# A change to a kernel

A Trainium2 kernel in raw Bass. Each change is traced through the code before it is run; then its result is given, and at the end why.

## The kernel

This version passes the check below. Parts that the changes do not touch are left out, as marked.

~~~python
from contextlib import ExitStack
import numpy as np
import concourse.bass as bass
from concourse import mybir
F32 = mybir.dt.float32
BF16 = mybir.dt.bfloat16
U8 = mybir.dt.uint8
U32 = mybir.dt.uint32
I32 = mybir.dt.int32
ALU = mybir.AluOpType
ACT = mybir.ActivationFunctionType
AX = mybir.AxisListType.X
P = 128
B, S, D = 2, 1024, 256
T = B * S // P
TB = S // P
J = 77
DC = D // P
# ... lines 19 to 52 left out
class Scope:
    def __init__(self, k, ctx, name):
        self.k, self.nc, self.ctx, self.name = k, k.nc, ctx, name
    def sb(self, name, shape, dt=F32):
        return self.ctx.enter_context(self.nc.sbuf_tensor(f"{self.name}_{name}", shape, dt))
    def pair(self, name, shape, dt=F32):
        return [self.sb(f"{name}{u}", shape, dt) for u in range(2)]
    def bank(self, name, width=512):
        return self.ctx.enter_context(self.nc.psum_tensor(f"{self.name}_{name}_bank", [P, width], F32))
# ... lines 62 to 65 left out
    def lasting_sems(self, name, n=2):
        return [self.k.ctx.enter_context(self.nc.semaphore(f"{self.name}_{name}{u}")) for u in range(n)]
# ... lines 68 to 106 left out
    def __init__(self, name, heads, nslot, w, parts, scale, blocks=None, mask=None):
        self.name, self.heads, self.nslot, self.w, self.parts, self.scale = name, heads, nslot, w, parts, scale
# ... lines 109 to 119 left out
class Folded:
    def __init__(self, nc, a):
        self.nrow = B * a.hj + D
        self.fold = nc.dram_tensor(f"{a.name}_dram_fold", (P, a.heads, B, DC, J), F32, kind="Internal").ap()
# ... lines 124 to 126 left out
def fold_contexts(nc, k, s, block, jobs, direct=None):
# ... lines 128 to 150 left out
    heads = [(j, h) for j in tensors for h in range(j.a.heads)]
# ... lines 152 to 319 left out
def load_x(nc, k, block, after=None):
# ... lines 321 to 325 left out
def attention(nc, k, a, d):
# ... lines 327 to 330 left out
    with ExitStack() as ctx:
        if first:
            k.folded[a.name] = Folded(nc, a)
            fold = Scope(k, ctx, a.name).sb("fold", [P, a.heads, B, DC, J])
# ... lines 335 to 341 left out
        before, k.uncombined = k.uncombined, None
# ... lines 343 to 349 left out
        if not first:
            fold = s.sb("fold", [P, a.heads, B, DC, J])
        vw = s.sb("vw", [P, B, nch, D])
        c3 = s.sb("c3", [3, B * a.hj + D], BF16)
        src = k.folded[a.name]
        fold_in, vw_in, c3_in = s.sem("foldin"), s.sem("vwin"), s.sem("c3in")
        xn, xn_t = s.pair("xn", [P, D]), s.pair("xnt", [P, DC, P])
        probs, probs_t = s.pair("probs", [P, a.hj]), s.pair("probst", [P, nch, P])
        mx, total, inv = s.pair("mx", [P, a.heads]), s.pair("total", [P, a.heads]), s.pair("inv", [P, a.heads])
        turned_ps, out_ps = s.bank("turned"), s.bank("out")
        score_ps = [s.bank(f"score{g}") for g in range(3)]
        pt_ps = [s.bank(f"pt{g}") for g in range(3)]
        quads = [range(q, min(q + 4, nch)) for q in range(0, nch, 4)]
        if a.mask:
            masked = s.sb("masked", [P, 6 * J])
            drop = s.pair("drop", [P, J], U8)
# ... lines 366 to 372 left out
        copied = s.steps("copied")
        scored = s.steps("scored", *(f"g{g}" for g in range(ngr)))
        masking = s.steps("masking", *(("mul", "add") if a.mask == "keys" else (f"g{g}" for g in range(ngr))))
        maxed = s.steps("maxed", *(f"g{g}" for g in range(ngr)))
        exped = s.steps("exped", *(f"g{g}" for g in range(ngr)))
# ... lines 378 to 382 left out
        if ahead:
# ... lines 384 to 388 left out
            routed, logged = s.steps("routed"), s.steps("logged")
        if before:
            K = before.m.top
# ... lines 392 to 401 left out
        with nc.Block() as block:
# ... lines 403 to 426 left out
            def _(dve):
# ... lines 428 to 482 left out
                def maxima(t, u):
                    dve.wait_ge(exped.sem, exped.at(t - 2, exped.names[-1]))
                    for g, (h0, h1) in enumerate(a.groups):
# ... lines 486 to 489 left out
                        nc.vector.tensor_reduce(mx[u][:, h0:h1], score_ps[g][:, 0:(h1 - h0) * J].rearrange("p (h j) -> p h j", j=J),
                                                AX, ALU.max, negate=True).then_inc(maxed.sem, 1)
                def scale(t, u):
                    dve.wait_ge(exped.sem, exped.at(t, exped.names[-1]))
# ... lines 494 to 496 left out
                    nc.vector.tensor_tensor(p3, p3, inv[u][:, :].unsqueeze(2).broadcast_to([P, a.heads, J]), ALU.mult).then_inc(scaled.sem, 1)
                def add(t, u):
                    dve.wait_ge(mixed.sem, mixed.at(t, "mixed"))
                    nc.vector.tensor_tensor(row(k.x, t), row(k.x, t), out_ps[:, 0:D], ALU.add).then_inc(added.sem, 1)
# ... lines 501 to 520 left out
                def log(t, u):
# ... lines 522 to 525 left out
                    if ahead.m.cap is None:
                        nc.vector.tensor_tensor(row(ahead.logits, t), out_ps[:, D:D + e], ahead.bias[:, :], ALU.add).then_inc(logged.sem, 1)
                    else:
                        stand_alone(dve, dve_waited)
                        nc.vector.tensor_copy(row(ahead.logits, t), out_ps[:, D:D + e]).then_inc(logged.sem, 1)
# ... lines 531 to 568 left out
            def _(act):
                for st in (copied, exped, p_copied):
                    act.sem_inc(st.sem, 2 * st.n)
                def copy_x(t, u):
                    act.wait_ge(turned.sem, turned.at(t, "turned"))
                    act.wait_ge(scored.sem, scored.at(t - 2, scored.names[-1]))
                    nc.scalar.copy(xn_t[u][:, :, :], turned_ps[:, 0:D].rearrange("p (c n) -> p c n", c=DC)).then_inc(copied.sem, 1)
                def exp(t, u):
                    act.wait_ge(p_turned.sem, p_turned.at(t - 2, p_turned.names[-1]))
                    for g, (h0, h1) in enumerate(a.groups):
                        act.wait_ge(maxed.sem, maxed.at(t, f"g{g}"))
# ... lines 580 to 582 left out
                        last.then_inc(exped.sem, 1)
# ... lines 584 to 598 left out
                def recopy(t, u):
# ... lines 600 to 602 left out
                    if ahead.m is M0:
                        nc.scalar.copy(ahead.xn_t[:, :, bass.ts(t, P)], x_t)
# ... lines 605 to 611 left out
            def _(pe):
                for st in (turned, scored, p_turned, mixed):
                    pe.sem_inc(st.sem, 2 * st.n)
                def turn(t, u):
                    pe.wait_ge(normed.sem, normed.at(t, "normed"))
                    pe.wait_ge(copied.sem, copied.at(t - 1, "copied"))
# ... lines 618 to 622 left out
                def return_x(t, u):
                    pe.wait_ge(renormed.sem, renormed.at(t, "xm"))
                    pe.wait_ge(copied.sem, last_but(copied, t, 5, "copied"))
# ... lines 626 to 629 left out
                def route_x(t, u):
# ... lines 631 to 634 left out
                    pe.wait_ge(logged.sem, logged.at(t - 1, "logged"))
                    for c in range(DC):
                        last = nc.tensor.matmul(out_ps[:, D:D + ahead.m.e], xm_t[u][:, c, :], ahead.wr[:, c, :], start=c == 0, stop=c == DC - 1)
                    last.then_inc(routed.sem, 1)
                def score(t, u):
                    pe.wait_ge(copied.sem, copied.at(t, "copied"))
                    b = t // TB
                    if isinstance(t, int) and t == 0:
                        pe.wait_ge(c3_in, 16)
                        if not first:
                            pe.wait_ge(fold_in, 16)
                    for g, (h0, h1) in enumerate(a.groups):
                        width = (h1 - h0) * J
                        pe.wait_ge(exped.sem, exped.at(t - 1, f"g{g}"))
                        nc.tensor.matmul(score_ps[g][:, 0:width], k.ones3[:, :], c3[:, bass.ds(b * a.hj + h0 * J, width)],
                                         start=True, stop=False, skip_group_check=True)
                        for c in range(DC):
                            hs = [h for h in range(h0, h1) if c in a.blocks[h]]
                            if hs:
                                last = nc.tensor.matmul(score_ps[g][:, (hs[0] - h0) * J:(hs[-1] + 1 - h0) * J].rearrange("p (h j) -> p h j", j=J),
                                                        xn_t[u][:, c, :], fold[:, hs[0]:hs[-1] + 1, bass.ds(b, 1), c, :].rearrange("p h o j -> p h (o j)"),
                                                        start=False, stop=True, skip_group_check=True)
                        last.then_inc(scored.sem, 1)
# ... lines 658 to 666 left out
                def mix(t, u):
                    b = t // TB
# ... lines 669 to 671 left out
                    if ahead and (not isinstance(t, int) or t >= 4):
                        pe.wait_ge(logged.sem, logged.at(t - 4, "logged"))
                    nc.tensor.matmul(out_ps[:, 0:D], k.ones3[:, :], c3[:, B * a.hj:], start=True, stop=False)
                    for q, cs in enumerate(quads):
                        pe.wait_ge(p_copied.sem, p_copied.at(t, f"q{q}"))
                        for c in cs:
                            n = a.chunks[c][1]
                            last = nc.tensor.matmul(out_ps[:, 0:D], probs_t[u][0:n, c, :],
# ... lines 680 to 682 left out
                if ahead:
                    for st in (returned, routed):
                        pe.sem_inc(st.sem, 2 * st.n)
                    pipeline(pe, T, *later((3, turn_p), (0, turn), (3, mix), (1, score), (5, return_x), (6, route_x)))
                else:
                    pipeline(pe, T, *later((3, turn_p), (3, mix), (1, score), (0, turn)))
# ... lines 689 to 701 left out
PROB_CHUNKS = [(c, min(P, 16 * J - c)) for c in range(0, 16 * J, P)]
HEADS_OF = [(c0 // J, (c0 + n - 1) // J + 1) for c0, n in PROB_CHUNKS]
HEAD_GROUPS = [(0, 6), (6, 12), (12, 16)]
QUADS = [range(0, 4), range(4, 8), range(8, 10)]
LH_OUT = 16 * 17
def low_rank_attention(nc, k, name, d):
    m, md = k.experts_after[name]
    E, K = m.e, m.top
# ... lines 710 to 712 left out
    with ExitStack() as ctx:
        old, old_runs = begin_stage(k)
        s = Scope(k, ctx, name)
        fold, values = s.sb("fold", [P, 16, B, J]), s.sb("values", [P, B, len(PROB_CHUNKS), 51])
        drop, masked = s.sb("drop", [P, T, J], U8), s.sb("masked", [P, 6 * J])
        c3, none3, bo3 = s.sb("c3", [3, 16 * B * J], BF16), s.sb("none3", [3, LH_OUT], BF16), s.sb("bo3", [3, D], BF16)
# ... lines 719 to 726 left out
        before16, sofar = s.sb("before16", [P, P], BF16), s.pair("sofar", [P, E])
        xn, xn_t = s.pair("xn", [P, D]), s.pair("xnt", [P, DC, P])
        probs, probs_t = s.pair("probs", [P, HJ]), s.pair("probst", [P, len(PROB_CHUNKS), P])
        mx, inv, o, o_t = s.pair("mx", [P, 16]), s.pair("inv", [P, 16]), s.pair("o", [P, D]), s.pair("ot", [P, DC, P])
        st6, mv, ve, rstd = s.pair("st", [P, 6]), s.pair("mv", [P, 2]), s.pair("ve", [P, 1]), s.pair("rstd", [P, 1])
        idx, idxf = s.pair("idx", [P, 8], U32), s.pair("idxf", [P, K])
        onehot, picked = s.pair("onehot", [P, K, E]), s.sb("picked", [P, K, E])
        chosen = s.pair("chosen", [P, E], BF16)
        slotf, over = s.sb("slotf", [P, K]), s.sb("over", [P, K])
        shifted, exped_top, sum_top, inv_top, kept = (s.sb(n, [P, T, K]) for n in ("shifted", "expedtop", "sumtop", "invtop", "kept"))
        turned_ps, out_ps = s.bank("turned"), s.bank("out")
        score_ps = [s.bank(f"score{g}") for g in range(3)]
# ... lines 739 to 745 left out
        normed, turned, copied, scored = s.sem("normed"), s.sem("turned"), s.sem("copied"), s.sem("scored")
        masking, maxed, exped = s.sem("masking"), s.sem("maxed"), s.sem("exped")
        p_turned, p_copied, valued, inverted, unloaded = s.sem("pturned"), s.sem("pcopied"), s.sem("valued"), s.sem("inverted"), s.sem("unloaded")
        o_turned, o_copied, y_made, added = s.sem("oturned"), s.sem("ocopied"), s.sem("ymade"), s.sem("added")
        restat, powered, renormed, returned, recopied = (s.sem(n) for n in ("restat", "powered", "renormed", "returned", "recopied"))
        routed, logged, ranked, summed, counted, picking, placed = (s.sem(n) for n in ("routed", "logged", "ranked", "summed", "counted", "picking", "placed"))
# ... lines 752 to 757 stand in the diff
            @block.sync
            def _(sp):
                for n0, n1 in old_runs:
                    sp.sem_clear(range(n0, n1))
                sp.dma_start(wk[:, :, :], d["wk"]).then_inc(loaded, 16)
# ... lines 763 to 770 left out
                sp.dma_start(drop[:, :, :], d["mask"].rearrange("(t p) j -> p t j", p=P)).then_inc(mask_in, 16)
# ... lines 772 to 777 left out
                sp.dma_start(c3[:, :], parts_dram.rearrange("i h n -> i (h n)")).then_inc(parts_in, 16)
                sp.dma_start(bo3[:, :], bo_dram).then_inc(parts_in, 16)
            @block.gpsimd
            def _(pool):
# ... lines 782 to 789 left out
                def power(t):
                    pool.wait_ge(restat, 3 * (t + 1))
                    nc.gpsimd.tensor_tensor(rstd[t % 2][:, :], ve[t % 2][:, :], k.minus_half[:, 0:1], ALU.pow).then_inc(powered, 1)
                def scatter(t):
                    pool.wait_ge(placed, t + 1)
                    for i in range(K):
# ... lines 796 to 806 stand in the diff
                nc.vector.memset(none3[:, :], 0.0)
                nc.vector.tensor_copy(before16[:, :], k.before[:, :])
                nc.vector.memset(sofar[0][:, :], 0.0).then_inc(rows_copied, 1)
                dve.wait_ge(rows_made, 1)
                nc.vector.tensor_copy(crow[0][:, :], out_ps[0:16, 0:B * J]).then_inc(rows_copied, 1)
                step = 0
# ... lines 813 to 824 left out
                nc.vector.tensor_tensor(brow[0][:, :], bo[:, :], out_ps[0:1, D:2 * D], ALU.add).then_inc(rows_copied, 1)
# ... lines 826 to 841 left out
                nc.vector.tensor_copy(k.mean[:, :], k.mv[:, :, 0]).then_inc(chain, 1)
                dve.wait_ge(chain, T + 3)
                dve.wait_ge(rooted, 1)
                dve.wait_ge(mask_in, 16)
                def norm(t):
                    if t >= 2:
# ... lines 848 to 863 stand in the diff
                    nc.vector.reciprocal(inv[t % 2][:, :], o_ps[:, :, 16]).then_inc(inverted, 1)
                    dve.wait_ge(inverted, T + t + 1)
                    if t >= 2:
                        dve.wait_ge(o_turned, t - 1)
                    nc.vector.tensor_tensor(o[t % 2][:, :].rearrange("p (h e) -> p h e", e=16), o_ps[:, :, 0:16],
                                            inv[t % 2][:, :].unsqueeze(2).broadcast_to([P, 16, 16]), ALU.mult).then_inc(unloaded, 1)
# ... lines 870 to 884 left out
                def log(t):
                    dve.wait_ge(routed, t + 1)
                    nc.vector.tensor_copy(ahead.logits[:, t, :], out_ps[:, LH_OUT:LH_OUT + E]).then_inc(logged, 1)
                def rank(t):
                    n = 5 * t
                    dve.wait_ge(logged, t + 1)
# ... lines 891 to 896 left out
                    nc.vector.tensor_tensor(onehot[t % 2][:, :, :], k.iota[:, 0:E].unsqueeze(1).broadcast_to([P, K, E]),
                                            idxf[t % 2][:, :].unsqueeze(2).broadcast_to([P, K, E]), ALU.is_equal).then_inc(ranked, 1)
                    dve.wait_ge(ranked, n + 4)
                    if t >= 1:
                        dve.wait_ge(counted, t)
                        dve.wait_ge(summed, t)
# ... lines 903 to 913 stand in the diff
                    nc.vector.tensor_scalar(over[:, :], ahead.pos[:, t, :], float(m.cap), NOWHERE, ALU.is_ge, ALU.mult).then_inc(picking, 1)
                    nc.vector.scalar_tensor_tensor(slotf[:, :], idxf[t % 2][:, :], float(m.stride), ahead.pos[:, t, :],
                                                   ALU.mult, ALU.add).then_inc(picking, 1)
# ... lines 917 to 938 stand in the diff
                nc.vector.tensor_scalar(kept[:, :, :], ahead.pos[:, :, :], float(m.cap), None, ALU.is_lt).then_inc(chain, 1)
                dve.wait_ge(exped, NG * T + 1)
                nc.vector.tensor_reduce(sum_top[:, :, 0], exped_top[:, :, :], AX, ALU.add).then_inc(chain, 1)
                dve.wait_ge(chain, T + 6)
                nc.vector.reciprocal(inv_top[:, :, 0], sum_top[:, :, 0]).then_inc(chain, 1)
                nc.vector.tensor_tensor(exped_top[:, :, :], exped_top[:, :, :], kept[:, :, :], ALU.mult).then_inc(chain, 1)
                dve.wait_ge(chain, T + 8)
                nc.vector.tensor_tensor(ahead.weights[:, :, :], exped_top[:, :, :], inv_top[:, :, 0:1].broadcast_to([P, T, K]), ALU.mult).then_inc(chain, 1)
                dve.wait_ge(chain, T + 9)
            @block.scalar
            def _(act):
# ... lines 950 to 952 left out
                for i in range(8):
                    act.wait_ge(kt_made, i + 1)
                    nc.scalar.activation(kt[:, i, :], score_ps[i % 3][:, 0:B * J], ACT.Identity, bias=bks[:, i:i + 1], scale=1 / 8).then_inc(kt_copied, 1)
                for h in range(16):
                    act.wait_ge(fold_made, h + 1)
                    nc.scalar.copy(fold[:, h, :, :].rearrange("p b j -> p (b j)"), pt_ps[h % 3][:, 0:B * J]).then_inc(fold_copied, 1)
                def copy_x(t):
                    act.wait_ge(turned, t + 1)
                    if t >= 2:
                        act.wait_ge(scored, NG * (t - 1))
                    nc.scalar.copy(xn_t[t % 2][:, :, :], turned_ps[:, 0:D].rearrange("p (c n) -> p c n", c=DC)).then_inc(copied, 1)
                def exp(t):
                    if t >= 2:
                        act.wait_ge(p_turned, 3 * (t - 1))
                    for g, (h0, h1) in enumerate(HEAD_GROUPS):
                        act.wait_ge(maxed, NG * t + g + 1)
                        for h in range(h0, h1):
                            last = nc.scalar.activation(probs[t % 2][:, h * J:(h + 1) * J], score_ps[g][:, (h - h0) * J:(h - h0 + 1) * J], ACT.Exp,
                                                        bias=mx[t % 2][:, h:h + 1])
                        last.then_inc(exped, 1)
# ... lines 973 to 989 left out
                def recopy(t):
                    act.wait_ge(returned, t + 1)
                    nc.scalar.copy(ahead.xn_t[:, :, t * P:(t + 1) * P], turned_ps[:, 0:D].rearrange("p (c n) -> p c n", c=DC)).then_inc(recopied, 1)
# ... lines 993 to 1004 left out
                nc.scalar.activation(exped_top[:, :, :], shifted[:, :, :], ACT.Exp).then_inc(exped, 1)
            @block.tensor
            def _(pe):
                pe.wait_ge(loaded, 64)
                for i in range(8):
# ... lines 1010 to 1012 left out
                    nc.tensor.matmul(score_ps[i % 3][:, 0:B * J], wk[r0:r0 + 32, c, :], k.ctx_t[r0:r0 + 32, c, :], start=True, stop=True).then_inc(kt_made, 1)
                pe.wait_ge(kt_copied, 8)
                for i in range(8):
                    last = nc.tensor.matmul(out_ps[0:16, 0:B * J], bq[:, i, :], kt[:, i, :], start=i == 0, stop=i == 7)
# ... lines 1017 to 1024 left out
                for i in range(8):
                    last = nc.tensor.matmul(out_ps[0:1, D:2 * D], bv[:, i:i + 1], wo[:, i, :], start=i == 0, stop=i == 7)
# ... lines 1027 to 1036 left out
                def turn(t):
                    pe.wait_ge(normed, t + 1)
                    if t >= 6:
                        pe.wait_ge(recopied, t - 5)
                    elif t >= 5:
                        pe.wait_ge(o_copied, t - 4)
                    elif t >= 1:
                        pe.wait_ge(copied, t)
# ... lines 1045 to 1064 stand in the diff
                        if t >= 1:
                            pe.wait_ge(p_copied, 3 * (t - 1) + q + 1)
                        if q == 2 and t >= 2:
                            pe.wait_ge(added, t - 1)
                        for c in cs:
                            c0, n = PROB_CHUNKS[c]
                            last = nc.tensor.transpose(pt_ps[q][0:n, (c - cs[0]) * P:(c - cs[0] + 1) * P], probs[t % 2][:, c0:c0 + n], k.ident[:, :])
                        last.then_inc(p_turned, 1)
                def value(t):
                    b = t // TB
                    if t >= 1:
# ... lines 1076 to 1083 stand in the diff
                        for c in cs:
                            (c0, n), (h0, h1) = PROB_CHUNKS[c], HEADS_OF[c]
                            last = nc.tensor.matmul(out_ps[:, 17 * h0:17 * h1], probs_t[t % 2][0:n, c, :], values[0:n, b, c, 0:17 * (h1 - h0)],
                                                    start=False, stop=True, skip_group_check=True)
                    last.then_inc(valued, 1)
                def turn_o(t):
                    pe.wait_ge(unloaded, t + 1)
                    pe.wait_ge(copied, min(t + 4, T - 1) + 1)
# ... lines 1092 to 1096 left out
                def project(t):
                    pe.wait_ge(o_copied, t + 1)
                    pe.wait_ge(p_copied, 3 * min(t + 1, T - 1) + 3)
                    if t >= 1:
                        pe.wait_ge(added, t)
                    nc.tensor.matmul(pt_ps[2][:, D:2 * D], k.ones3[:, :], bo3[:, :], start=True, stop=False)
                    for c in range(DC):
                        last = nc.tensor.matmul(pt_ps[2][:, D:2 * D], o_t[t % 2][:, c, :], wp[:, c, :], start=False, stop=c == DC - 1)
                    last.then_inc(y_made, 1)
# ... lines 1106 to 1109 left out
                        pe.wait_ge(recopied, t)
                    for c in range(DC):
                        last = nc.tensor.transpose(turned_ps[:, c * P:(c + 1) * P], ahead.rows[t % R][:, c * P:(c + 1) * P], k.ident[:, :])
                    last.then_inc(returned, 1)
                def count(t):
# ... lines 1115 to 1127 stand in the diff
                    if t >= 1:
                        pe.wait_ge(logged, t)
                    for c in range(DC):
                        last = nc.tensor.matmul(out_ps[:, LH_OUT:LH_OUT + E], ahead.xn_t[:, c, t * P:(t + 1) * P], ahead.wr[:, c, :],
                                                start=c == 0, stop=c == DC - 1, skip_group_check=True)
                    last.then_inc(routed, 1)
                for step in range(T + 8):
                    if step < T:
                        turn(step)
                    if 0 <= step - 3 < T:
                        turn_p(step - 3)
                    if 0 <= step - 4 < T:
# ... lines 1140 to 1155 stand in the diff
    E, K, G = m.e, m.top, m.group
    groups = T // G
    F = m.hidden
    HC, HP = 2, F // 2
    N = G * P
    with ExitStack() as ctx:
        s = Scope(k, ctx, m.name + "r")
        lg, pr = r.ahead.logits, s.sb("pr", [P, G, E])
        mx, tot, inv = s.sb("mx", [P, G]), s.sb("tot", [P, G]), s.sb("inv", [P, G])
        top, idx, idxf = s.sb("top", [P, G, 8]), s.sb("idx", [P, G, 8], U32), s.sb("idxf", [P, G, K])
        onehot, picked = s.sb("onehot", [P, G, K, E]), s.sb("picked", [P, G, K, E])
        mask, cum = s.pair("mask", [P, G, E]), s.pair("cum", [P, G + 1, E])
        pos, over, kept, slotf = (s.sb(n, [P, G, K]) for n in ("pos", "over", "kept", "slotf"))
        tsum, tmax, tinv, wk = s.sb("tsum", [P, G]), s.sb("tmax", [P, G]), s.sb("tinv", [P, G]), s.sb("wk", [P, G, K])
        y_ps, pos_ps = [s.bank("y0"), s.bank("y1")], s.bank("pos")
# ... lines 1171 to 1179 left out
        shifted, exped = s.steps("shifted", "max", "sub"), s.steps("exped")
        ranked = s.steps("ranked", "sum", "inv", "prob", "top", "idx", "idxf", "onehot", "mask", *(f"cum{j}" for j in range(G)))
        counted = s.steps("counted")
        placed = s.steps("placed", "picked", "pos", "tsum", "tmax", "tinv", "wk", "kept", "over", "slotf", "slot", "rows", "slots", "weights")
        gu_made, gated, hidden, y_made, added = (s.steps(n) for n in ("gumade", "gated", "hidden", "ymade", "added"))
        def per_e(ap):
            return ap.rearrange("p g k -> p (g k)").unsqueeze(2).broadcast_to([P, G * K, E])
        with nc.Block() as block:
            @block.sync
            def _(sp):
# ... lines 1190 to 1194 left out
                if m is not M0:
                    for e in range(E):
                        sp.dma_start(r.w2[:, e, :, :], d["w2"][e].rearrange("(c p) f -> p c f", p=P)).then_inc(r.w_in, 16)
            @block.gpsimd
            def _(pool):
# ... lines 1200 to 1202 left out
                def scatter(c, u):
                    pool.wait_ge(placed.sem, placed.at(c, "rows"))
                    stand_alone(pool, pool_waited)
                    for j in range(G):
                        for i in range(K):
                            nc.gpsimd.indirect_dma_start(r.xbuf[:, :], bass.IndirectOffsetOnAxis(slot[u][:, j, i:i + 1], 0), xs[u][:, j, :], None,
                                                         bounds_check=m.rows - 1, oob_is_err=False).then_inc(scattered[u], 16)
                pipeline(pool, groups, (0, scatter))
# ... lines 1211 to 1213 left out
            def _(dve):
                for st in (shifted, ranked, placed, hidden, added):
# ... lines 1216 to 1218 left out
                def rank(c, u):
# ... lines 1220 to 1222 left out
                    nc.vector.tensor_reduce(mx[:, :], lgc, AX, ALU.max).then_inc(shifted.sem, 1)
                    dve.wait_ge(shifted.sem, shifted.at(c, "max"))
                    nc.vector.tensor_tensor(lgc, lgc, mx[:, :].unsqueeze(2).broadcast_to([P, G, E]), ALU.subtract).then_inc(shifted.sem, 1)
                    dve.wait_ge(exped.sem, exped.at(c, "exped"))
                    nc.vector.tensor_reduce(tot[:, :], pr[:, :, :], AX, ALU.add).then_inc(ranked.sem, 1)
# ... lines 1228 to 1230 left out
                    nc.vector.tensor_tensor(pr[:, :, :], pr[:, :, :], inv[:, :].unsqueeze(2).broadcast_to([P, G, E]), ALU.mult).then_inc(ranked.sem, 1)
# ... lines 1232 to 1244 left out
                    nc.vector.tensor_tensor(onehot[:, :, :, :].rearrange("p g k e -> p (g k) e"),
                                            r.iota[:, 0:E].unsqueeze(1).broadcast_to([P, G * K, E]), per_e(idxf[:, :, :]), ALU.is_equal).then_inc(ranked.sem, 1)
                    done("onehot")
                    nc.vector.tensor_reduce(mask[u][:, :, :], onehot[:, :, :, :].rearrange("p g k e -> p g e k"), AX, ALU.add).then_inc(ranked.sem, 1)
                    done("mask")
                    dve.wait_ge(counted.sem, counted.at(c - 1, "counted"))
# ... lines 1251 to 1254 left out
                def place(c, u):
                    def done(name):
                        dve.wait_ge(placed.sem, placed.at(c, name))
                    dve.wait_ge(counted.sem, counted.at(c, "counted"))
                    for j in range(G):
                        last = nc.vector.tensor_tensor(picked[:, j, :, :], onehot[:, j, :, :],
                                                       pos_ps[:, j * E:(j + 1) * E].unsqueeze(1).broadcast_to([P, K, E]), ALU.mult)
                    last.then_inc(placed.sem, 1)
                    done("picked")
                    nc.vector.tensor_reduce(pos[:, :, :].rearrange("p g k -> p (g k)"), picked[:, :, :, :].rearrange("p g k e -> p (g k) e"),
                                            AX, ALU.add).then_inc(placed.sem, 1)
                    nc.vector.tensor_reduce(tsum[:, :], top[:, :, 0:K], AX, ALU.add).then_inc(placed.sem, 1)
                    done("tsum")
                    nc.vector.tensor_scalar(tmax[:, :], tsum[:, :], TOP_EPS, None, ALU.max).then_inc(placed.sem, 1)
                    done("tmax")
                    nc.vector.reciprocal(tinv[:, :], tmax[:, :]).then_inc(placed.sem, 1)
                    done("tinv")
                    nc.vector.tensor_tensor(wk[:, :, :], top[:, :, 0:K], tinv[:, :].unsqueeze(2).broadcast_to([P, G, K]), ALU.mult).then_inc(placed.sem, 1)
                    cap = float(m.cap or B * S + 1)
                    nc.vector.tensor_scalar(kept[:, :, :], pos[:, :, :], cap, None, ALU.is_lt).then_inc(placed.sem, 1)
                    nc.vector.tensor_scalar(over[:, :, :], pos[:, :, :], cap, NOWHERE, ALU.is_ge, ALU.mult).then_inc(placed.sem, 1)
                    done("over")
                    nc.vector.scalar_tensor_tensor(slotf[:, :, :], idxf[:, :, :], float(m.stride), pos[:, :, :],
                                                   ALU.mult, ALU.add).then_inc(placed.sem, 1)
                    done("slotf")
                    if m.cap is None:
                        nc.vector.tensor_copy(r.idxf[:, bass.ts(c, G), :], idxf[:, :, :]).then_inc(placed.sem, 1)
                        nc.vector.tensor_copy(r.pos[:, bass.ts(c, G), :], pos[:, :, :]).then_inc(placed.sem, 2)
                    else:
                        reuse(dve, scattered, c, u, G * K)
                        nc.vector.tensor_tensor(slot[u][:, :, :], slotf[:, :, :], over[:, :, :], ALU.add).then_inc(placed.sem, 1)
                        for j in range(G):
                            last = nc.vector.tensor_scalar(xs[u][:, j, :], row(k.x, c * G + j), col(k.mean, c * G + j), col(k.rstd, c * G + j),
                                                           ALU.subtract, ALU.mult)
                        last.then_inc(placed.sem, 1)
                        done("slot")
                        nc.vector.tensor_copy(r.slots[:, bass.ts(c, G), :], slot[u][:, :, :]).then_inc(placed.sem, 1)
                    nc.vector.tensor_tensor(r.weights[:, bass.ts(c, G), :], wk[:, :, :], kept[:, :, :], ALU.mult).then_inc(placed.sem, 1)
# ... lines 1293 to 1303 left out
                if shared:
                    pipeline(dve, groups, (0, rank), (0, place), (1, hide), (1, add), peel=2)
                else:
                    pipeline(dve, groups, (0, rank), (0, place), peel=2)
                dve.wait_ge(placed.sem, placed.at(groups - 1, "weights"))
            @block.scalar
            def _(act):
                for st in (exped, gated):
                    act.sem_inc(st.sem, 2 * st.n)
                def exp(c, u):
                    act.wait_ge(shifted.sem, shifted.at(c, "sub"))
                    act.wait_ge(ranked.sem, ranked.at(c - 1, "idx"))
                    nc.scalar.activation(pr[:, :, :], lg[:, bass.ts(c, G), :], ACT.Exp).then_inc(exped.sem, 1)
# ... lines 1317 to 1322 left out
            def _(pe):
# ... lines 1324 to 1333 left out
                def count(c, u):
                    pe.wait_ge(ranked.sem, ranked.at(c, f"cum{G - 1}"))
                    pe.wait_ge(placed.sem, placed.at(c - 1, "picked"))
                    nc.tensor.matmul(pos_ps[:, 0:G * E], r.before[:, :], mask[u][:, :, :].rearrange("p g e -> p (g e)"), start=True, stop=False)
                    nc.tensor.matmul(pos_ps[:, 0:G * E], r.ones[:, :], cum[u][:, 0:G, :].rearrange("p g e -> p (g e)"), start=False, stop=True).then_inc(counted.sem, 1)
# ... lines 1339 to 1350 left out
                else:
                    pipeline(pe, groups, (0, count))
                    if m.cap is None:
                        pe.wait_ge(placed.sem, placed.at(groups - 1, "picked"))
                        nc.tensor.matmul(pos_ps[:, 0:E], r.ones[:, :], cum[groups % 2][:, 0, :], start=True, stop=True).then_inc(r.totals, 1)
# ... lines 1356 to 1358 left out
def lay_out_slots(nc, k, m, r, pos_ps, scattered):
    E, K = m.e, m.top
    with ExitStack() as ctx:
# ... lines 1362 to 1365 left out
        onehot = s.sb("onehot", [P, T * K, E])
# ... lines 1367 to 1369 left out
        chain, normed, copied = s.sem("chain"), s.steps("normed"), s.steps("copied")
        with nc.Block() as block:
            @block.vector
            def _(dve):
# ... lines 1374 to 1401 left out
                def prepare(t, u):
# ... lines 1403 to 1405 left out
                    nc.vector.tensor_copy(slot[u][:, :], row(r.slots, t)).then_inc(copied.sem, 1)
                pipeline(dve, T, (0, prepare), peel=2)
            @block.gpsimd
            def _(pool):
                pool.wait_ge(r.zeroed, 16 * r.nzero)
                def scatter(t, u):
                    pool.wait_ge(normed.sem, normed.at(t, "normed"))
                    pool.wait_ge(copied.sem, copied.at(t, "copied"))
                    stand_alone(pool, pool_waited)
                    for i in range(K):
                        nc.gpsimd.indirect_dma_start(r.xbuf[:, :], bass.IndirectOffsetOnAxis(slot[u][:, i:i + 1], 0), xs[u][:, :], None,
                                                     bounds_check=m.rows - 1, oob_is_err=False).then_inc(scattered[u], 16)
# ... lines 1418 to 1420 left out
def narrow_experts(nc, k, m, d, r):
# ... lines 1422 to 1424 left out
    NX, NG, ND = 4, 4, 6
    with ExitStack() as ctx:
# ... lines 1427 to 1444 left out
        turned, copied, gu_made = s.sem("turned"), s.sem("copied"), s.sem("gumade")
# ... lines 1446 to 1616 left out
def wide_experts(nc, k, m, d, r):
    HC, R = m.hidden // P, m.tile
    with ExitStack() as ctx:
# ... lines 1620 to 1626 left out
        turned, copied, w1_copied = s.steps("turned"), s.steps("copied"), s.steps("w1copied")
# ... lines 1628 to 1656 left out
                    pe.wait_ge(copied.sem, copied.at(t - 2, "copied"))
# ... lines 1658 to 1661 left out
                    pe.wait_ge(copied.sem, copied.at(t, "copied"))
# ... lines 1663 to 1715 left out
def combine(nc, k, m, r, jobs):
    K = m.top
    G = 8 // K
    with ExitStack() as ctx:
# ... lines 1720 to 1724 left out
        copied = s.steps("copied")
# ... lines 1726 to 1730 left out
                    pool.wait_ge(copied.sem, copied.at(g, "copied"))
# ... lines 1732 to 1785 left out
        r.iota, r.before, r.ones = k.iota, k.before, k.ones
# ... lines 1787 to 1812 left out
LH, LD = 8, 64
# ... lines 1814 to 1823 left out
    here, before = t + (t // TB + 1), t + t // TB
# ... lines 1825 to 1827 left out
def local_attention(nc, k, d, l, y_in, y_out, lo):
    with ExitStack() as ctx:
# ... lines 1830 to 1838 left out
        mx, nb, total, inv = s.pair("mx", [P, LH]), s.pair("nb", [P, LH]), s.pair("total", [P, LH]), s.pair("inv", [P, LH])
        probs, probs_t = s.pair("probs", [P, LH, 2 * P]), s.pair("probst", [P, LH, 2, P])
        o, o_t = s.pair("o", [P, INNER]), s.pair("ot", [P, 4, P])
        score_ps = [s.bank(f"score{j}") for j in range(4)]
        q_ps, k_ps, v_ps, c_ps = s.bank("q"), s.bank("k"), s.bank("v"), s.bank("c")
        loaded, ready, h_in = s.sem("loaded"), s.sem("ready"), s.sems("hin")
        turned, copied = s.steps("turned"), s.steps("copied")
# ... lines 1846 to 1850 left out
        scored = s.steps("scored", *"0123")
        maxed = s.steps("maxed", *(f"{w}{j}" for j in range(4) for w in ("max", "bias")))
        exped = s.steps("exped", *"0123")
# ... lines 1854 to 1857 left out
        with nc.Block() as block:
# ... lines 1859 to 1987 left out
            def _(pe):
# ... lines 1989 to 1998 left out
                def project(t, u):
                    pe.wait_ge(copied.sem, copied.at(t, "copied"))
                    for i, ps in enumerate((q_ps, k_ps, v_ps)):
                        if i < 2:
                            pe.wait_ge(qk_copied.sem, qk_copied.at(t - 1, "qk"[i]))
                        else:
                            pe.wait_ge(added.sem, added.at(t - 2, "added"))
                        for c in range(DC):
                            last = nc.tensor.matmul(ps[:, :], h_t[u][:, c, :], wqkv[:, c, i * INNER:(i + 1) * INNER],
                                                    start=c == 0, stop=c == DC - 1)
                        last.then_inc(projected.sem, 1)
# ... lines 2010 to 2017 left out
                def score(t, u):
                    pe.wait_ge(qk_copied.sem, qk_copied.at(t, "k"))
                    first = 1 - (t % TB + (TB - 1)) // TB
                    for j in range(4):
                        pe.wait_ge(p_copied.sem, p_copied.at(t - 1, f"{j}"))
                        nc.tensor.matmul(score_ps[j][:, :], lo.ident16[:, :], lo.shut[:, bass.ts(first, 1), :].rearrange("p o n -> p (o n)"),
                                         start=True, stop=False, skip_group_check=True)
                    for j0 in (0, 2):
                        for i in range(2):
                            for j in (j0, j0 + 1):
                                hh = SCORE_BANKS[j][i]
                                p0 = LD * (hh % 2)
                                for w, kt in enumerate((k_t[1 - u], k_t[u])):
                                    c0 = i * 2 * P + w * P
                                    last = nc.tensor.matmul(score_ps[j][:, c0:c0 + P], q_t[u][p0:p0 + LD, hh // 2, :], kt[p0:p0 + LD, hh // 2, :],
                                                            start=False, stop=True, skip_group_check=True)
                                if i == 1:
                                    last.then_inc(scored.sem, 1)
# ... lines 2036 to 2045 left out
                    pe.wait_ge(copied.sem, copied.at(t + 1, "copied") if not isinstance(t, int) or t + 1 < T else copied.at(t, "copied"))
# ... lines 2047 to 2065 left out
def local_feed_forward(nc, k, d, l, y_in, y_out, lo):
    with ExitStack() as ctx:
# ... lines 2068 to 2083 left out
        powered, turned, copied = s.steps("powered"), s.steps("turned"), s.steps("copied")
# ... lines 2085 to 2214 left out
                    pe.wait_ge(copied.sem, copied.at(t - 2, "copied"))
# ... lines 2216 to 2221 left out
                        pe.wait_ge(copied.sem, copied.at(4 * g + 3, "copied"))
# ... lines 2223 to 2328 left out
    before, here = np.where(i > j, SHUT, 0.0), np.where(i < j, SHUT, 0.0)
# ... lines 2330 to 2344 left out
        k.ones3 = s.sb("ones3", [3, P], BF16)
        k.ctx_t = s.sb("ctxt", [P, DC, B * J])
        k.folded = {}
        k.iota, k.before, k.ones = s.sb("iota", [P, 64]), s.sb("before", [P, P]), s.sb("ones", [P, P])
# ... lines 2349 to 2417 left out
def context_rows(ctx):
    out = np.zeros((P, B, len(PROB_CHUNKS), 3, 17), ctx.dtype)
    heads = ctx.reshape(B, J, 16, 16)
# ... lines 2421 to 2505 left out
~~~

## The check

Each version is built for the chip and then run in the instruction-level simulator with its race detector on. The run must end, and the outputs must be finite and agree with the reference within bounds. A version can fail by a data race, a semaphore race, a deadlock, NaN or inf, wrong values, a read of memory that it has not written, or a refusal by the build. The simulator fills memory that was never written with NaN and refuses most reads of bytes that still belong to an earlier tile. The race detector takes semaphore waits and drains, with what follows from them, as order. Queue order serves between TensorE's matmuls and transposes, except in the row-tile case below; on another engine it does not order a compute instruction's write after an earlier compute instruction's read, whatever the distance. It also counts as data races, when nothing orders them, two engines on one PSUM bank and 32-partition quadrant, reads included; two matmuls from different row tiles of one tiling mode into one bank and quadrant; and two Pool instructions in which different Q7 cores both read or both write the same 16 partitions, the cores being counted from each operand's start partition. A wait on an engine's compute instruction covers its earlier compute instructions. Most reads of SBUF or PSUM bytes last written under another tensor's name are refused, padding included.

## Change 1, to the kernel above

~~~diff
--- before.py
+++ after.py
@@ -752,6 +752,7 @@
         parts_dram = nc.dram_tensor(f"{name}_dram_parts", (3, 16, B * J), BF16, kind="Internal").ap()
         bo_dram = nc.dram_tensor(f"{name}_dram_bo", (3, D), BF16, kind="Internal").ap()
         NG = 3
+        pos_ps = score_ps[2][:, 448:448 + E]
         def heads(ps, h0, h1):
             return ps[:, 0:(h1 - h0) * J].rearrange("p (h j) -> p h j", j=J)
         with nc.Block() as block:
@@ -796,11 +797,11 @@
                         nc.gpsimd.indirect_dma_start(k.slot_buffers[m.name][0][:, :], bass.IndirectOffsetOnAxis(ahead.slots[:, t, i:i + 1], 0),
                                                      ahead.rows[t % R][:, :], None,
                                                      bounds_check=m.rows - 1, oob_is_err=False).then_inc(ahead.scattered[t % R], 16)
-                for step in range(4, T + 8):
+                for step in range(4, T + 9):
                     if 0 <= step - 4 < T:
                         power(step - 4)
-                    if 0 <= step - 7 < T:
-                        scatter(step - 7)
+                    if 0 <= step - 8 < T:
+                        scatter(step - 8)
             @block.vector
             def _(dve):
                 nc.vector.memset(masked[:, :], MASKED).then_inc(chain, 1)
@@ -848,16 +849,15 @@
                         dve.wait_ge(turned, t - 1)
                     nc.vector.tensor_scalar(xn[t % 2][:, :], k.x[:, t, :], k.mean[:, t:t + 1], k.rstd[:, t:t + 1],
                                             ALU.subtract, ALU.mult).then_inc(normed, 1)
-                def mask_and_max(t):
-                    for g, (h0, h1) in enumerate(HEAD_GROUPS):
-                        dve.wait_ge(scored, NG * t + g + 1)
-                        nc.vector.copy_predicated(heads(score_ps[g], h0, h1), drop[:, t, :].unsqueeze(1).broadcast_to([P, h1 - h0, J]),
-                                                  masked[:, 0:(h1 - h0) * J].rearrange("p (h j) -> p h j", j=J)).then_inc(masking, 1)
+                def mask_and_max(t, g):
+                    h0, h1 = HEAD_GROUPS[g]
+                    dve.wait_ge(scored, NG * t + g + 1)
+                    nc.vector.copy_predicated(heads(score_ps[g], h0, h1), drop[:, t, :].unsqueeze(1).broadcast_to([P, h1 - h0, J]),
+                                              masked[:, 0:(h1 - h0) * J].rearrange("p (h j) -> p h j", j=J)).then_inc(masking, 1)
                     if t >= 2:
                         dve.wait_ge(exped, NG * (t - 1))
-                    for g, (h0, h1) in enumerate(HEAD_GROUPS):
-                        dve.wait_ge(masking, NG * t + g + 1)
-                        nc.vector.tensor_reduce(mx[t % 2][:, h0:h1], heads(score_ps[g], h0, h1), AX, ALU.max, negate=True).then_inc(maxed, 1)
+                    dve.wait_ge(masking, NG * t + g + 1)
+                    nc.vector.tensor_reduce(mx[t % 2][:, h0:h1], heads(score_ps[g], h0, h1), AX, ALU.max, negate=True).then_inc(maxed, 1)
                 def unload(t):
                     o_ps = out_ps[:, 0:LH_OUT].rearrange("p (h e) -> p h e", e=17)
                     dve.wait_ge(valued, t + 1)
@@ -903,11 +903,11 @@
                     nc.vector.tensor_reduce(chosen[t % 2][:, :], onehot[t % 2][:, :, :].rearrange("p k e -> p e k"), AX, ALU.max).then_inc(ranked, 1)
                     dve.wait_ge(ranked, n + 5)
                     nc.vector.tensor_tensor(sofar[1 - t % 2][:, :], sofar[t % 2][:, :], chosen[t % 2][:, :], ALU.add).then_inc(summed, 1)
+                def pick(t):
+                    dve.wait_ge(counted, t + 1)
+                    nc.vector.tensor_tensor(picked[:, :, :], onehot[t % 2][:, :, :], pos_ps.unsqueeze(1).broadcast_to([P, K, E]), ALU.mult).then_inc(picking, 1)
                 def place(t):
                     n = 4 * t
-                    dve.wait_ge(counted, t + 1)
-                    nc.vector.tensor_tensor(picked[:, :, :], onehot[t % 2][:, :, :],
-                                            out_ps[:, LH_OUT + E:LH_OUT + 2 * E].unsqueeze(1).broadcast_to([P, K, E]), ALU.mult).then_inc(picking, 1)
                     dve.wait_ge(picking, n + 1)
                     nc.vector.tensor_reduce(ahead.pos[:, t, :], picked[:, :, :], AX, ALU.add).then_inc(picking, 1)
                     dve.wait_ge(picking, n + 2)
@@ -917,22 +917,26 @@
                     dve.wait_ge(picking, n + 4)
                     nc.vector.tensor_tensor(ahead.slots[:, t, :], slotf[:, :], over[:, :], ALU.add).then_inc(placed, 1)
                 norm(0)
-                for step in range(T + 8):
+                for step in range(T + 9):
                     if 0 <= step - 2 < T:
-                        mask_and_max(step - 2)
+                        mask_and_max(step - 2, 0)
+                        mask_and_max(step - 2, 1)
+                    if 0 <= step - 8 < T:
+                        pick(step - 8)
+                    if 0 <= step - 2 < T:
+                        mask_and_max(step - 2, 2)
                     if step + 1 < T:
                         norm(step + 1)
                     if 0 <= step - 5 < T:
                         renorm(step - 5)
+                    if 0 <= step - 8 < T:
+                        place(step - 8)
                     if 0 <= step - 3 < T:
                         unload(step - 3)
                     if 0 <= step - 4 < T:
                         add(step - 4)
                     if 0 <= step - 6 < T:
                         log(step - 6)
-                    if 0 <= step - 7 < T:
-                        place(step - 7)
-                    if 0 <= step - 6 < T:
                         rank(step - 6)
                 top = ahead.top[:, :, 0:K]
                 nc.vector.tensor_tensor(shifted[:, :, :], top, ahead.top[:, :, 0:1].broadcast_to([P, T, K]), ALU.subtract).then_inc(chain, 1)
@@ -1045,20 +1049,20 @@
                     for c in range(DC):
                         last = nc.tensor.transpose(turned_ps[:, c * P:(c + 1) * P], xn[t % 2][:, c * P:(c + 1) * P], k.ident[:, :])
                     last.then_inc(turned, 1)
-                def score(t):
-                    b = t // TB
-                    pe.wait_ge(copied, t + 1)
-                    for g, (h0, h1) in enumerate(HEAD_GROUPS):
-                        if t >= 1:
-                            pe.wait_ge(exped, NG * (t - 1) + g + 1)
-                        nc.tensor.matmul(heads(score_ps[g], h0, h1), k.ones3[:, :],
-                                         c3[:, :].rearrange("i (h b j) -> i h b j", h=16, b=B)[:, h0:h1, b, :], start=True, stop=False, skip_group_check=True)
-                        for c in range(DC):
-                            hs = [h for h in range(h0, h1) if h // 8 == c]
-                            if hs:
-                                last = nc.tensor.matmul(heads(score_ps[g], h0, h1)[:, hs[0] - h0:hs[-1] + 1 - h0, :], xn_t[t % 2][:, c, :],
-                                                        fold[:, hs[0]:hs[-1] + 1, b, :], start=False, stop=True, skip_group_check=True)
-                        last.then_inc(scored, 1)
+                def score(t, g):
+                    b, (h0, h1) = t // TB, HEAD_GROUPS[g]
+                    if g == 0:
+                        pe.wait_ge(copied, t + 1)
+                    if t >= 1:
+                        pe.wait_ge(exped, NG * (t - 1) + g + 1)
+                    nc.tensor.matmul(heads(score_ps[g], h0, h1), k.ones3[:, :],
+                                     c3[:, :].rearrange("i (h b j) -> i h b j", h=16, b=B)[:, h0:h1, b, :], start=True, stop=False, skip_group_check=True)
+                    for c in range(DC):
+                        hs = [h for h in range(h0, h1) if h // 8 == c]
+                        if hs:
+                            last = nc.tensor.matmul(heads(score_ps[g], h0, h1)[:, hs[0] - h0:hs[-1] + 1 - h0, :], xn_t[t % 2][:, c, :],
+                                                    fold[:, hs[0]:hs[-1] + 1, b, :], start=False, stop=True, skip_group_check=True)
+                    last.then_inc(scored, 1)
                 def turn_p(t):
                     for q, cs in enumerate(QUADS):
                         pe.wait_ge(exped, NG * t + (2 if q == 0 else 3))
@@ -1076,8 +1080,6 @@
                         pe.wait_ge(unloaded, t)
                     if t >= 4:
                         pe.wait_ge(logged, t - 3)
-                    if t >= 5:
-                        pe.wait_ge(placed, t - 4)
                     nc.tensor.matmul(out_ps[:, 0:LH_OUT], k.ones3[:, :], none3[:, :], start=True, stop=False, skip_group_check=True)
                     for q, cs in enumerate(QUADS):
                         pe.wait_ge(p_copied, 3 * t + q + 1)
@@ -1115,13 +1117,10 @@
                     pe.wait_ge(ranked, 5 * (t + 1))
                     if t >= 1:
                         pe.wait_ge(summed, t)
-                    pe.wait_ge(unloaded, min(t + 4, T - 1) + 1)
-                    pe.wait_ge(logged, t + 1)
-                    if t >= 1:
-                        pe.wait_ge(placed, t)
-                    at = out_ps[:, LH_OUT + E:LH_OUT + 2 * E]
-                    nc.tensor.matmul(at, before16[:, :], chosen[t % 2][:, :], start=True, stop=False, skip_group_check=True)
-                    nc.tensor.matmul(at, k.ones[:, :], sofar[t % 2][:, :], start=False, stop=True, skip_group_check=True).then_inc(counted, 1)
+                        pe.wait_ge(picking, 4 * (t - 1) + 1)
+                    pe.wait_ge(exped, NG * (min(t + 5, T - 1) + 1))
+                    nc.tensor.matmul(pos_ps, before16[:, :], chosen[t % 2][:, :], start=True, stop=False, skip_group_check=True)
+                    nc.tensor.matmul(pos_ps, k.ones[:, :], sofar[t % 2][:, :], start=False, stop=True, skip_group_check=True).then_inc(counted, 1)
                 def route_x(t):
                     pe.wait_ge(recopied, t + 1)
                     pe.wait_ge(unloaded, min(t + 3, T - 1) + 1)
@@ -1140,16 +1139,19 @@
                         turn_o(step - 4)
                     if 0 <= step - 3 < T:
                         value(step - 3)
+                    if 0 <= step - 4 < T:
+                        project(step - 4)
                     if 0 <= step - 5 < T:
                         return_x(step - 5)
-                    if 0 <= step - 4 < T:
-                        project(step - 4)
-                    if 0 <= step - 7 < T:
-                        count(step - 7)
                     if 0 <= step - 6 < T:
                         route_x(step - 6)
                     if 0 <= step - 1 < T:
-                        score(step - 1)
+                        score(step - 1, 0)
+                        score(step - 1, 1)
+                    if 0 <= step - 7 < T:
+                        count(step - 7)
+                    if 0 <= step - 1 < T:
+                        score(step - 1, 2)
         old.close()
 def route(nc, k, m, d, r):
     shared = m is M0
~~~

### Trace

1. Hunks, in order.
- Line 752: new view `pos_ps = score_ps[2][:, 448:448 + E]`, in the bank of score group 2.
- Pool loop: range to `T + 9`; `scatter` moves from step-7 to step-8.
- `mask_and_max(t)` becomes `mask_and_max(t, g)`: the same copy and reduction, one group per call (`scored`, `masking`, `exped`, `maxed`).
- `pick(t)` is split out of `place`; it reads `pos_ps` instead of `out_ps[:, LH_OUT + E:...]` and increments `picking`.
- DVE loop: `T + 9` steps; `pick(step - 8)` stands between groups 1 and 2; `place(step - 8)` after `renorm`; `log` and `rank` under one condition.
- `score(t)` becomes `score(t, g)`.
- `value` loses its wait on `placed`.
- `count` writes `pos_ps`; the waits on `unloaded`, `logged` and `placed` go, and waits on `picking` and `exped` come.
- PE loop: `project` before `return_x`; `count(step - 7)` between score groups 1 and 2.

2. Does the view fit? Group 2 is heads 12 to 16, so scores fill columns 0 to 308. The view starts at 448 in a 512-column bank, leaving 64. The value of `E` is not printed, but `k.iota` is 64 wide and `k.iota[:, 0:E]` is read, so `E` is at most 64. The operands are legal: TensorE writes PSUM, VectorE reads one PSUM input. The columns are disjoint from the scores.

3. Does the `start=True` of `count` wreck a score sum? The Trainium skill's PSUM page says the first matmul of a group clears the written bits of the whole bank over the quadrants written, while leaving data. At PE step 7 `count(0)` runs after `score(6, 1)`, which is in another bank, and before `score(6, 2)`. The last group-2 score there is `score(5, 2)`, whose sum is complete. `score(6, 2)` opens with its own `start=True`. The second count matmul follows directly with `start=False` and adds onto set bits. The sums come out right.

4. Does `count` collide with readers of the previous scores? `pe.wait_ge(exped, NG * (min(t + 5, T - 1) + 1))` for t=0 asks 18: all three groups of tile 5. The exp reads of bank 2 are then complete, and by `maxed` the mask and maximum before them too. For t=9 it asks 45; for t=10 to 15 it asks 48, and 48 is tile 15 in full. This side closes.

5. Can the waits of `count` be met? `ranked` 5(t+1) and `summed` t come from DVE step t+6 or before. `picking` 4(t-1)+1 is `pick(t - 1)` at DVE step t+7. That pick stands behind `mask_and_max(t + 5, 1)`, whose scores PE issues at step t+6, and needs `counted` t, also PE step t+6. `exped` of tile t+5 needs `mask_and_max(t + 5, 2)` at DVE step t+7, fed by PE step t+6. Count is at PE step t+7, so none of the printed waits makes a cycle.

6. Do the `picking` numbers hold? Per tile: pick, reduction, over, slotf make four. `pick(t)` is the increment 4t+1, and `place` waits n+1, n+2 and n+4. For t=0: 1, 2, 4; for t=15: 61, 62, 64. `picked` is one buffer; its reduction for t-1 is waited for at n+2 before `pick(t)` overwrites it. `onehot[t % 2]` is rewritten by `rank(t)` in DVE step t+6, after `place(t - 2)` in the same step waited for `pick(t - 2)`. These hold by semaphores, not by queue order.

7. What about the final reader side: is the `pick` read of bank 2 ordered against the next writer of that bank? PE at step t+7 issues:
`count(step - 7)` and then `score(step - 1, 2)`.
For t=0 that is `count(0)` then `score(6, 2)`. The waits of `score(6, 2)` are `if g == 0: pe.wait_ge(copied, t + 1)`, not taken, and `pe.wait_ge(exped, NG * (t - 1) + g + 1)`, which is 18. `count(0)` already waited for 18, so this stalls nothing. The group's matmuls go straight into `score_ps[2][:, 0:308]`, all 128 partitions.

8. On DVE, step 8 runs `mask_and_max(6, 0)`, `mask_and_max(6, 1)`, then `pick(0)`. The last printed wait of `mask_and_max(6, 1)` that concerns PE is `scored` 20, met before `count(0)`. Then `dve.wait_ge(counted, t + 1)` asks 1, raised by the second count matmul. The `tensor_tensor` then reads `pos_ps` in `score_ps[2]`. Its release is precisely the moment PE goes on to `score(6, 2)`.

9. Does anything make `score(6, 2)` wait for `pick(0)`? The only PE wait that covers it is `picking` 4(t-1)+1 in `count(1)`, at PE step 8: later than `score(6, 2)`. `exped` 18 belongs to tile 5, whose maxima DVE issued in step 7, before `pick(0)`. Does `pick(0)` wait for `score(6, 2)`? That would need `scored` 21, which is asked by `mask_and_max(6, 2)`, after `pick(0)`. Neither direction is ordered.

10. Disjoint columns do not help. The PSUM page says a TensorE write and a VectorE read in one bank and quadrant collide whether or not the bytes overlap, and the check counts that pair. In the old code `score` came after `count` too, but in other banks, and the later `out_ps` writers waited on `placed`. The middle trip t=5 shows the same: `count(5)`, `score(11, 2)`, against `pick(5)`. For t=10 and above no score follows, so those trips are free.

11. Remaining places. The dropped `placed` wait of `value` protected the count columns in `out_ps`, which nothing reads now. `project` before `return_x`: `project(t)` waits `o_copied`, fed by `turn_o(t)` just before; ACT's order there is not printed. `place` is one step later against `renorm`, which reuses `ahead.rows[t % R]`; the value of `R` and the lines of `renorm` are left out, so that is not judged. Pool's `scatter(step - 8)` up to step 23 covers tile 15.

12. Weighing: one fault, met at t=0 and again through t=9 on every schedule, since the two sides have no semaphore path. The unprinted `R` and ACT order leave a small chance of a hang instead. Values should be right in themselves. The forecast is that the race detector reports a PSUM bank conflict between the `pick` read and the group-2 score matmuls.

Verdict before the run: it fails with a data race (chance of passing: 4 in 100).

### Result

The version failed with a data race.

~~~text
PsumBankConflict: PSUM bank conflict (core 0): DVE READ(a0_score2_bank) and the earlier PE WRITE(a0_score2_bank) both use PSUM bank 4, partitions 0-31, and nothing orders them: the earlier instruction is PE instruction #249 and engine DVE is only synchronized with PE instructions through #248.
Prior Instruction I-2595 :  PE Matmult wait:S[a0_exped]>=18 out=[dt.float32@a0_score2_bank_set:[[512, 128], [1, 308]]] in=[dt.bfloat16@a0_c3_set+1848:[[2464, 3], [154, 4], [1, 77]], dt.bfloat16@all_ones3_set:[[128, 3], [1, 128]]] start_tensor_calc=True stop_tensor_calc=False tile_size=(32, 128) tile_position=(0, 0) 
Current Instruction I-854 : DVE TensorTensor wait:S[a0_counted]>=1 out=[dt.float32@a0_picked_set:[[512, 128], [1, 512]]] in=[dt.float32@a0_onehot0_set:[[512, 128], [1, 512]], dt.float32@a0_score2_bank_set+448:[[512, 128], [0, 8], [1, 64]]] op=AluOpType.mult  update:S[a0_picking]++1
~~~

## Trying a fix

Step 9 found this fault: the DVE read is `pick(0)` after `a0_counted` 1, and PE #249 is the opening matmul of `score(6, 2)`, waiting only for `a0_exped` 18. Group 2 of tile t must wait for `pick(t - 6)`, `picking` 4(t-6)+1.

~~~diff
--- before.py
+++ after.py
@@ -1056,4 +1056,6 @@
                     if t >= 1:
                         pe.wait_ge(exped, NG * (t - 1) + g + 1)
+                    if g == 2 and t >= 6:
+                        pe.wait_ge(picking, 4 * (t - 6) + 1)
                     nc.tensor.matmul(heads(score_ps[g], h0, h1), k.ones3[:, :],
                                      c3[:, :].rearrange("i (h b j) -> i h b j", h=16, b=B)[:, h0:h1, b, :], start=True, stop=False, skip_group_check=True)
~~~

Each group-2 score from tile 6 on now follows the pick that reads its bank. The pick needs only score groups 0 and 1 of that tile and the count, all issued earlier on PE, so the new wait makes no cycle. Counts run 1, 5, up to 37 for tile 15. The remaining risk lies in the unprinted `R`, the unprinted ACT order and the moved `project`, where a deadlock could have been hidden; that seems unlikely. Chance of passing: 86 in 100.

The patched version passed the check.

The run confirms that the new wait orders `pick(t - 6)` before the group-2 scores of tile t; no chip ran it. This cures the race and keeps the change's layout, but gives up the overlap of that pick with those matmuls. The forecast's "needs only score groups 0 and 1 of that tile and the count" is false: on DVE the pick also stands behind `log(t - 5)`, which waits `routed`. That wait makes no cycle, because `route_x(t - 5)` is issued earlier in the same PE step than the group-2 score of tile t.

## Why change 1 failed

The deciding rule is the check's own, and the Trainium skill's page on PSUM gives it too: two engines need order per bank and quadrant, whichever columns they use. Before the change, `log(t + 1)` put the read after `route_x(t + 1)`, and `value` waited `placed`. A chip is exposed too: that page reports PSUM_COLLISION and mostly wrong data for such a reader when the accesses overlap.

The trace in hindsight. Step 9 decided it, with steps 7 and 8 supplying the exact pair and the value 18.

Step 9, "The only PE wait that covers it is `picking`", is false. In PE step 8 `route_x(2)` waits `unloaded` 6, set by `unload(5)` after `pick(0)`; `count(1)` also waits `exped` 21, as does `score(7, 2)`. All come after `score(6, 2)`, so the finding stands.

Step 10, "the later `out_ps` writers waited on `placed`", is false for `route_x`. After old `count(0)`, `route_x(1)` wrote `out_ps` without that wait; `log(1)`, ahead of `place(0)` on DVE, waited `routed` 2.

Step 2 left `E` open; the message gives 64, ending the view at column 512. Step 11's ACT order and `R` rested on left-out lines; the patched version's pass settles them for the check.

To carry over. When a result moves into a PSUM bank that another group also uses, find for each access the waits or drains, or what follows from them, that order it against another engine's accesses to the same bank and 32-partition quadrant, even at disjoint columns. A reader that waits only for its own producer is exposed to a write there issued right after that producer, unless something orders that write and the read.
